# A change to a kernel

A Trainium2 kernel in Tile for eight cores. Each change is traced through the code before it is run; then its result is given, and at the end why.

## The inputs

From the reference program:

~~~python
kernel_name = 'mk_seq_postln_d1_jaxref_r8_dfd1be'
_drawn_inputs = setup_float32
def setup_float32(seed: int=0):
    np.random.seed(seed)
    _w = jnp.asarray
    def _L0_attn_setup():
        import jax, jax.numpy as jnp
        import numpy as np
        EPS = 1e-06
        def _rmsnorm(x, w):
            ms = jnp.mean(jnp.square(x), axis=-1, keepdims=True)
            return x * jax.lax.rsqrt(ms + EPS) * w
        key = jax.random.key(0)
        k1, k2, k3 = jax.random.split(key, 3)
        B, T, D = (4, 512, 128)
        d_inner = D
        x = jax.random.normal(k1, (B, T, D), dtype=jnp.float32)
        w_norm = jnp.ones((D,), dtype=jnp.float32)
        W_in = jax.random.normal(k2, (D, 3 * d_inner), dtype=jnp.float32) / np.sqrt(D)
        lambda_log = jnp.full((d_inner,), -0.5, dtype=jnp.float32)
        W_out = jax.random.normal(k3, (d_inner, D), dtype=jnp.float32) / np.sqrt(d_inner)
        return {'x': x, 'w_norm': w_norm, 'W_in': W_in, 'lambda_log': lambda_log, 'W_out': W_out}
    _L0_attn_in = _L0_attn_setup()
    def _L0_ffn_setup():
        import jax, jax.numpy as jnp
        import numpy as np
        HIDDEN = 128
        INTER = 256
        NUM_EXPERTS = 8
        TOPK = 2
        STD = 0.02
        key = jax.random.key(0)
        k1, k2, k3, k4 = jax.random.split(key, 4)
        return {'hidden_states': jax.random.normal(k1, (1, 256, HIDDEN), dtype=jnp.float32), 'w1': jax.random.normal(k2, (NUM_EXPERTS, 2 * INTER, HIDDEN), dtype=jnp.float32) * STD, 'w2': jax.random.normal(k3, (NUM_EXPERTS, HIDDEN, INTER), dtype=jnp.float32) * STD, 'router_w': jax.random.normal(k4, (NUM_EXPERTS, HIDDEN), dtype=jnp.float32) * STD}
    _L0_ffn_in = _L0_ffn_setup()
    _d = {'L0_attn_x': _L0_attn_in['x'], 'L0_attn_w_norm': _L0_attn_in['w_norm'], 'L0_attn_W_in': _L0_attn_in['W_in'], 'L0_attn_lambda_log': _L0_attn_in['lambda_log'], 'L0_attn_W_out': _L0_attn_in['W_out'], 'L0_ffn_w1': _L0_ffn_in['w1'], 'L0_ffn_w2': _L0_ffn_in['w2'], 'L0_ffn_router_w': _L0_ffn_in['router_w']}
    _x0 = _d['L0_attn_x']
    _d['L0_attn_x'] = jax.random.normal(jax.random.fold_in(jax.random.key(0), 1), (8, 1024, 128), dtype=_x0.dtype)
    del _x0
    return _d
def setup_float32(seed=0):
    import zlib
    import numpy as np
    out = dict(_drawn_inputs(seed))
    spreads = {'L0_attn_w_norm': (1.0, 0.6), 'L0_attn_lambda_log': (-0.5, 0.6)}
    factors = {'L0_ffn_w1': 8.0, 'L0_ffn_w2': 8.0, 'L0_ffn_router_w': 8.0}
    for name, (base, spread) in spreads.items():
        noise = np.random.default_rng([zlib.crc32(name.encode()), seed]).standard_normal(out[name].shape)
        drawn = base * np.exp(spread * noise) if base else spread * noise
        out[name] = jnp.asarray(drawn.astype(out[name].dtype))
    for name, factor in factors.items():
        out[name] = (out[name] * factor).astype(out[name].dtype)
    return out
def setup_inputs():
    return {k: jnp.asarray(v).astype(jnp.bfloat16) for k, v in setup_float32(0).items()}
~~~

## The kernel

This version passes the check below.

~~~python
import ml_dtypes
import numpy as np
import concourse.bass as bass
import concourse.tile as tile
from concourse import mybir
from concourse.libnrt import PhysicalAddress, get_dma_mask_from_physical, logical_to_physical_core_id
BF = mybir.dt.bfloat16
F32 = mybir.dt.float32
AF = mybir.ActivationFunctionType
OP = mybir.AluOpType
AX = mybir.AxisListType
ET = mybir.EngineType
NCH = 4
TC = 256
J = 2
P = 128
def input_shard_spec():
    return {"L0_attn_x": (("core_a", "core_b", "hbm"), None, None)}
def _route(arm, rank):
    node = getattr(arm.pa, "node_id", 0)
    tgt = int(logical_to_physical_core_id(arm.logical - rank, node))
    pa = PhysicalAddress.from_phys(tgt, node)
    return pa.pnc, pa.rid, get_dma_mask_from_physical(arm.pa.phys, tgt)
def _arrivals(arm):
    node = getattr(arm.pa, "node_id", 0)
    n = 0
    for r in range(1, 8):
        src = int(logical_to_physical_core_id(arm.logical + r, node))
        n += get_dma_mask_from_physical(src, arm.pa.phys).bit_count()
    return n
def kernel(tc, ins, outs):
    nc = tc.nc
    V, S, G, T = nc.vector, nc.scalar, nc.gpsimd, nc.tensor
    out = outs[0]
    x = ins["L0_attn_x"][0]
    PSUM = bass.MemoryType.PSUM
    cnp = np.zeros((P, P + J * 136), dtype=np.float32)
    cnp[:, :P] = np.eye(P)
    cnp[0, P:] = np.tile(np.concatenate([np.zeros(P), np.arange(8) * -4e-6]), J)
    cst_d = nc.inline_tensor(cnp.astype(ml_dtypes.bfloat16), name="cst_c")
    with (
        tc.tile_pool(name="const", bufs=1) as cst,
        tc.tile_pool(name="keep", bufs=NCH) as kp,
        tc.tile_pool(name="work", bufs=3) as wk,
        tc.tile_pool(name="sm", bufs=4) as sm,
        tc.tile_pool(name="dr", bufs=NCH, space=bass.MemoryType.DRAM) as dr,
        tc.tile_pool(name="psg", bufs=2, space=PSUM) as psg,
        tc.tile_pool(name="psy", bufs=2, space=PSUM) as psy,
        tc.tile_pool(name="pso", bufs=2, space=PSUM) as pso,
        tc.tile_pool(name="psm", bufs=2, space=PSUM) as psm,
    ):
        S.preload_act_table(AF.Gelu)
        xt = cst.tile([P, NCH, J, P], BF, name="xt")
        xv = x.rearrange("(c p j) d -> p c j d", c=NCH, p=P)
        cc_ = cst.tile([P, P + J * 136], BF, name="cc_")
        win = cst.tile([P, 384], BF, name="win")
        wn = cst.tile([P, 1], BF, name="wn")
        ll = cst.tile([P, 1], BF, name="ll")
        wout = cst.tile([P, P], BF, name="wout")
        rw = cst.tile([8, P], BF, name="rw")
        nc.sync.dma_start(xt[:, 0], xv[:, 0])
        nc.scalar.dma_start(cc_[:], cst_d[:, :])
        nc.sync.dma_start(wn[:], ins["L0_attn_w_norm"].rearrange("(p o) -> p o", o=1))
        nc.scalar.dma_start(win[:], ins["L0_attn_W_in"][:, :])
        nc.sync.dma_start(xt[:, 1:], xv[:, 1:])
        nc.scalar.dma_start(wout[:], ins["L0_attn_W_out"][:, :])
        nc.sync.dma_start(ll[:], ins["L0_attn_lambda_log"].rearrange("(p o) -> p o", o=1))
        nc.scalar.dma_start(rw[:], ins["L0_ffn_router_w"][:, :])
        w1n = cst.tile([P, 8, 4, P], BF, name="w1n")
        w2n = cst.tile([P, 8, 256], BF, name="w2n")
        w1v = ins["L0_ffn_w1"].rearrange("e (p b) d -> p e b d", p=P)
        w2v = ins["L0_ffn_w2"].rearrange("e h i -> h e i")
        for q in range(4):
            nc.sync.dma_start(w1n[:, 2 * q : 2 * q + 2], w1v[:, 2 * q : 2 * q + 2])
            if q % 2 == 0:
                nc.sync.dma_start(w2n[:, 2 * q : 2 * q + 4], w2v[:, 2 * q : 2 * q + 4])
        eye = cc_[:, :P]
        mhalf = cst.tile([P, J], F32, name="mhalf")
        G.memset(mhalf[:], -0.5)
        ones = cst.tile([1, P], BF, name="ones")
        G.memset(ones[:], 1.0)
        wins = cst.tile([P, 384], BF, name="wins")
        RX = cst.tile([P, 136], BF, name="RX")
        RXl = cst.tile([P, 8], BF, name="RXl")
        RH = cst.tile([P, 136], BF, name="RH")
        RHl = cst.tile([P, 8], BF, name="RHl")
        def setup_in():
            wnf = cst.tile([P, 1], F32, name="wnf")
            V.tensor_scalar(wnf[:], wn[:], float(np.sqrt(P)), None, OP.mult)
            V.tensor_scalar(wins[:], win[:], wnf[:], None, OP.mult)
        def setup_out():
            lt = cst.tile([P, 1], F32, name="lt")
            S.activation(lt[:], ll[:], AF.Tanh, scale=0.5)
            lq = cst.tile([P, 1], F32, name="lq")
            V.tensor_scalar(lq[:], lt[:], -0.125, -0.125, OP.mult, OP.add)
            V.tensor_scalar(RH[:, :P], wout[:], lq[:], None, OP.mult)
            V.tensor_scalar(RX[:, :P], eye, 2.0, None, OP.mult)
            rs = cst.tile([8, 1], F32, name="rws")
            V.tensor_reduce(rs[:], rw[:], axis=AX.X, op=OP.add)
            rm = cst.tile([8, 1], F32, name="rwm")
            V.tensor_scalar(rm[:], rs[:], 1.0 / P, None, OP.mult)
            rc = cst.tile([8, P], F32, name="rwc")
            V.tensor_scalar(rc[:], rw[:], rm[:], None, OP.subtract)
            hl = cst.tile([8, 2, P], BF, name="rwhl")
            V.tensor_copy(hl[:, 0], rc[:])
            V.tensor_tensor(hl[:, 1], rc[:], hl[:, 0], OP.subtract)
            pt = psm.tile([P, 16 + P], BF, name="rwp", tag="m")
            for i in range(2):
                T.transpose(pt[:, i * 8 : i * 8 + 8], hl[:, i], cc_[:8, :8])
            T.transpose(pt[:, 16:], RH[:, :P], eye)
            rT = cst.tile([P, 16 + P], BF, name="rT")
            V.tensor_copy(rT[:], pt[:])
            V.tensor_scalar(RX[:, P:], rT[:, 0:8], 2.0, None, OP.mult)
            V.tensor_scalar(RXl[:], rT[:, 8:16], 2.0, None, OP.mult)
            pw = psm.tile([P, 8], F32, name="pw", tag="m")
            T.matmul(pw[:], rT[:, 16:], rT[:, 0:8], start=True, stop=False)
            T.matmul(pw[:], rT[:, 16:], rT[:, 8:16], start=False, stop=True)
            V.tensor_copy(RH[:, P:], pw[:])
            V.tensor_tensor(RHl[:], pw[:], RH[:, P:], OP.subtract)
        WT = cst.tile([P, 8, 768], BF, name="WT")
        def weights(e):
            pw = psm.tile([P, 768], BF, name="pw", tag="m")
            for b in range(4):
                T.transpose(pw[:, b * P : (b + 1) * P], w1n[:, e, b], eye)
            for h in range(2):
                T.transpose(pw[:, 512 + h * P : 512 + (h + 1) * P], w2n[:, e, h * P : (h + 1) * P], eye)
            o1 = WT[:, e, 0:512].rearrange("d (p b) -> d p b", b=4)
            i1 = pw[:, 0:512].rearrange("d (b p) -> d p b", b=4)
            if e % 2 == 0:
                S.copy(o1, i1)
                V.tensor_copy(WT[:, e, 512:], pw[:, 512:])
            else:
                V.tensor_copy(o1, i1)
                S.copy(WT[:, e, 512:], pw[:, 512:])
        def w1T(e, gy, h):
            o = gy * 256 + h * P
            return WT[:, e, o : o + P]
        def w2T(e, h):
            return WT[:, e, 512 + h * P : 512 + (h + 1) * P]
        def inv_sqrt(dst, src, add):
            t = sm.tile([P, J], F32, name="isq")
            V.tensor_scalar(t[:], src, add, None, OP.add)
            G.tensor_tensor(dst, t[:], mhalf[:], OP.pow)
        recv = [cst.tile([P, 7, TC], BF, name=f"recv{c}") for c in range(NCH)]
        with tc.collective(
            replica_groups=[list(range(8))], shared_outs=[r[:] for r in recv], sems=NCH
        ) as cc:
            st = [dict() for _ in range(NCH)]
            def A1(c):
                ss = kp.tile([P, J], F32, name="ss")
                sq = wk.tile([P, J, P], BF, name="sq")
                S.activation(sq[:, 0], xt[:, c, 0], AF.Square, accum_out=ss[:, 0:1])
                V.scalar_tensor_tensor(sq[:, 1], xt[:, c, 1], 1.0, xt[:, c, 1], OP.mult, OP.mult, accum_out=ss[:, 1:2])
                rstd = kp.tile([P, J], F32, name="rstd")
                inv_sqrt(rstd[:], ss[:], P * 1e-6)
                st[c]["rstd"] = rstd
            def A2(c):
                rstd = st[c]["rstd"]
                xn = wk.tile([P, J, P], BF, name="xn")
                pt = psm.tile([P, 2, TC], BF, name="pt", tag="m")
                for j in range(J):
                    V.tensor_scalar(xn[:, j], xt[:, c, j], rstd[:, j : j + 1], None, OP.mult)
                    T.transpose(pt[:, 0, j * P : (j + 1) * P], xn[:, j], eye)
                for j in range(J):
                    T.transpose(pt[:, 1, j * P : (j + 1) * P], xt[:, c, j], eye)
                xnT = wk.tile([P, TC], BF, name="xnT")
                V.tensor_copy(xnT[:], pt[:, 0])
                rhs = xnT[:].rearrange("d (j p) -> d p j", j=J)
                pg = psg.tile([P, 2, TC], F32, name="pgA", tag="g")
                pv = psy.tile([P, TC], F32, name="pvA", tag="y")
                for k in range(3):
                    o = pv[:] if k == 2 else pg[:, k]
                    T.matmul(o.rearrange("e (p j) -> e p j", j=J), wins[:, k * P : (k + 1) * P], rhs,
                             start=k != 1, stop=k != 0)
                tg = wk.tile([P, 2, TC], F32, name="tg")
                S.activation(tg[:], pg[:], AF.Tanh, scale=0.5)
                gv = wk.tile([P, TC], F32, name="gv")
                S.activation(gv[:], pv[:], AF.Gelu)
                xT = kp.tile([P, TC], BF, name="xT")
                S.copy(xT[:], pt[:, 1])
                st[c].update(tg=tg, gv=gv, xT=xT)
            def A3(c):
                tg, gv = st[c]["tg"], st[c]["gv"]
                aa = kp.tile([P, TC], F32, name="aa")
                G.tensor_scalar(aa[:], tg[:, 0], 0.5, 0.5, OP.mult, OP.add)
                m1 = wk.tile([P, TC], F32, name="m1")
                V.scalar_tensor_tensor(m1[:], tg[:, 1], 1.0, gv[:], OP.add, OP.mult)
                un = kp.tile([P, TC], F32, name="un")
                V.scalar_tensor_tensor(un[:], tg[:, 0], -1.0, m1[:], OP.add, OP.mult)
                st[c].update(aa=aa, un=un)
            def B1(c):
                h = kp.tile([P, TC], BF, name="h")
                V.tensor_tensor_scan(h[:], st[c]["aa"][:], st[c]["un"][:],
                                     0.0 if c == 0 else st[c - 1]["h"][:, TC - 1 : TC], OP.mult, OP.add)
                st[c]["h"] = h
                pz = psm.tile([P, J, 136], F32, name="pz", tag="m")
                T.matmul(pz[:].rearrange("p j n -> p (j n)"), ones[:], cc_[0:1, P:], start=True, stop=False)
                hv = h[:].rearrange("e (p j) -> e j p", j=J)
                xT = st[c]["xT"]
                for j in range(J):
                    xl = xT[:, j * P : (j + 1) * P]
                    T.matmul(pz[:, j], xl, RX[:], start=False, stop=False)
                    T.matmul(pz[:, j, P:], xl, RXl[:], start=False, stop=False)
                for j in range(J):
                    T.matmul(pz[:, j], hv[:, j], RH[:], start=False, stop=False)
                    T.matmul(pz[:, j, P:], hv[:, j], RHl[:], start=False, stop=j == J - 1)
                st[c]["pz"] = pz
            def B2(c):
                pz = st[c]["pz"]
                bs = sm.tile([P, J, 6], F32, name="bs")
                mv = kp.tile([P, J, 2], F32, name="mv")
                for j in range(J):
                    V.bn_stats(bs[:, j], pz[:, j, :P])
                    V.bn_aggr(mv[:, j], bs[:, j])
                r1 = kp.tile([P, J], F32, name="r1")
                inv_sqrt(r1[:], mv[:, :, 1], 1e-5)
                st[c].update(mv=mv, r1=r1)
            def B3(c):
                pz, mv, r1 = st[c]["pz"], st[c]["mv"], st[c]["r1"]
                x1 = wk.tile([P, J, P], BF, name="x1")
                px = psm.tile([P, TC], BF, name="px", tag="m")
                for j in range(J):
                    V.tensor_scalar(x1[:, j], pz[:, j, :P], mv[:, j, 0:1], r1[:, j : j + 1], OP.subtract, OP.mult)
                    T.transpose(px[:, j * P : (j + 1) * P], x1[:, j], eye)
                l = kp.tile([P, J, 8], F32, name="l")
                V.tensor_tensor(l[:], pz[:, :, P:], r1[:].unsqueeze(2).broadcast_to([P, J, 8]), OP.mult)
                x1T = kp.tile([P, TC], BF, name="x1T")
                V.tensor_copy(x1T[:], px[:])
                st[c].update(x1T=x1T, l=l)
            def B4(c):
                l = st[c]["l"]
                bc = lambda t: t.broadcast_to([P, J, 8])
                m8 = sm.tile([P, J, 8], F32, name="m8")
                for j in range(J):
                    V.max(m8[:, j], l[:, j])
                z = sm.tile([P, J, 8], F32, name="z")
                V.tensor_tensor(z[:], l[:], bc(m8[:, :, 0:1]), OP.subtract)
                th = sm.tile([P, J, 8], F32, name="th")
                S.activation(th[:], z[:], AF.Tanh, scale=0.5)
                sel = kp.tile([P, J, 8], F32, name="sel")
                V.tensor_tensor(sel[:], l[:], bc(m8[:, :, 1:2]), OP.is_ge)
                st[c].update(th=th, sel=sel)
            def B5(c):
                th, sel = st[c]["th"], st[c]["sel"]
                den = sm.tile([P, J, 8], F32, name="den")
                V.tensor_scalar(den[:], th[:], -1.0, 1.0, OP.mult, OP.add)
                rden = sm.tile([P, J, 8], F32, name="rden")
                V.reciprocal(rden[:], den[:])
                ex = sm.tile([P, J, 8], F32, name="ex")
                V.scalar_tensor_tensor(ex[:], th[:], 1.0, rden[:], OP.add, OP.mult)
                sme = sm.tile([P, J], F32, name="sme")
                V.tensor_reduce(sme[:], ex[:], axis=AX.X, op=OP.add)
                rs = sm.tile([P, J], F32, name="rs")
                V.reciprocal(rs[:], sme[:])
                sx = sm.tile([P, J, 8], F32, name="sx")
                V.tensor_tensor(sx[:], sel[:], ex[:], OP.mult)
                cw = kp.tile([P, 8, J], BF, name="cw")
                V.tensor_tensor(cw[:].rearrange("p e j -> p j e"), sx[:], rs[:].unsqueeze(2).broadcast_to([P, J, 8]), OP.mult)
                st[c]["cw"] = cw
            def B6(c):
                cw = st[c]["cw"]
                pc = psm.tile([8 * J, P], BF, name="pc", tag="m")
                T.transpose(pc[:], cw[:].rearrange("p e j -> p (e j)"), eye)
                ct = sm.tile([8 * J, P], BF, name="ct")
                S.copy(ct[:], pc[:])
                cd = dr.tile([8 * J, P], BF, name="cd")
                nc.sync.dma_start(cd[:], ct[:])
                cbc = kp.tile([P, 8, TC], BF, name="cbc")
                nc.sync.dma_start(cbc[:].rearrange("p e t -> p (e t)"),
                                  cd[:].rearrange("a b -> (a b)").partition_broadcast(P))
                st[c]["cbc"] = cbc
            units = [(c, e) for c in range(NCH) for e in range(8)]
            us = [dict() for _ in units]
            def U_xs(i):
                c, e = units[i]
                x1T = st[c]["x1T"]
                xs = wk.tile([P, TC], BF, name="xs")
                if c == 0:
                    cb = psm.tile([P, TC], F32, name="cb", tag="m")
                    for j in range(J):
                        T.matmul(cb[:, j * P : (j + 1) * P], st[c]["cw"][:, e, j : j + 1].broadcast_to([P, P]), eye,
                                 start=j == 0, stop=j == J - 1)
                    V.tensor_tensor(xs[:], x1T[:], cb[:], OP.mult)
                elif e % 2:
                    G.tensor_tensor(xs[:], x1T[:], st[c]["cbc"][:, e], OP.mult)
                else:
                    V.tensor_tensor(xs[:], x1T[:], st[c]["cbc"][:, e], OP.mult)
                us[i]["xs"] = xs
            def U_g(i):
                c, e = units[i]
                pg = psg.tile([P, 2, TC], F32, name="pg", tag="g")
                for h in range(2):
                    T.matmul(pg[:, h], w1T(e, 0, h), st[c]["x1T"][:], start=h == 0, stop=h == 1)
                sg = wk.tile([P, 2, TC], BF, name="sg")
                S.activation(sg[:], pg[:], AF.Silu)
                us[i]["sg"] = sg
            def U_y(i):
                c, e = units[i]
                py = psy.tile([P, 2, TC], F32, name="py", tag="y")
                for h in range(2):
                    T.matmul(py[:, h], w1T(e, 1, h), us[i]["xs"][:], start=h == 0, stop=h == 1)
                us[i]["py"] = py
            def U_gg(i):
                gg = wk.tile([P, 2, TC], BF, name="gg")
                V.tensor_tensor(gg[:], us[i]["py"][:], us[i]["sg"][:], OP.mult)
                us[i]["gg"] = gg
            def U_o(i):
                c, e = units[i]
                gg = us[i]["gg"]
                if e == 0:
                    po = pso.tile([P, J, P], F32, name="po", tag="o")
                    st[c]["po"] = po
                    for j in range(J):
                        T.matmul(po[:, j], st[c]["x1T"][:, j * P : (j + 1) * P], eye, start=j == 0, stop=False)
                po = st[c]["po"]
                for j in range(J):
                    for h in range(2):
                        T.matmul(po[:, j], gg[:, h, j * P : (j + 1) * P], w2T(e, h),
                                 start=False, stop=(e == 7 and h == 1 and j == J - 1))
            def L1(c):
                po = st[c]["po"]
                bs = sm.tile([P, J, 6], F32, name="bs")
                mv = kp.tile([P, J, 2], F32, name="mv2")
                for j in range(J):
                    V.bn_stats(bs[:, j], po[:, j])
                    V.bn_aggr(mv[:, j], bs[:, j])
                r2 = kp.tile([P, J], F32, name="r2")
                inv_sqrt(r2[:], mv[:, :, 1], 1e-5)
                st[c].update(mv2=mv, r2=r2)
            def L2(c):
                po, mv, r2 = st[c]["po"], st[c]["mv2"], st[c]["r2"]
                ot = kp.tile([P, J, P], BF, name="ot")
                for j in range(J):
                    V.tensor_scalar(ot[:, j], po[:, j], mv[:, j, 0:1], r2[:, j : j + 1], OP.subtract, OP.mult)
                ov = out.rearrange("b (c p j) d -> c p b (j d)", c=NCH, p=P)[c]
                for arm in tc.SwitchCoreId([ET.Pool, ET.SP], n=128):
                    rank = arm.logical % 8
                    if rank:
                        pid, rid, mask = _route(arm, rank)
                        cc.remote_dma(
                            recv[c][:, rank - 1], ot[:].rearrange("p j d -> p (j d)"),
                            remote_sem=cc.sems[c], pid=pid, routing_id=rid, dma_engine_mask=mask,
                        )
                    else:
                        if c == 0:
                            cc.wait_entry_barrier(synchronizes=[recv[c][:]])
                        cc.wait_inc(cc.sems[c], _arrivals(arm), acquire=[recv[c][:]])
                        nc.sync.dma_start(ov[:, 0], ot[:].rearrange("p j d -> p (j d)"))
                        nc.sync.dma_start(ov[:, 1:], recv[c][:])
            A1(0)
            setup_in()
            for c in range(1, NCH):
                A1(c)
            A2(0)
            A3(0)
            setup_out()
            A2(1)
            B1(0)
            A3(1)
            A2(2)
            B2(0)
            A3(2)
            A2(3)
            A3(3)
            S.preload_act_table(AF.Silu)
            B3(0)
            weights(0)
            B4(0)
            weights(1)
            B5(0)
            B1(1)
            weights(2)
            B2(1)
            weights(3)
            B3(1)
            B4(1)
            weights(4)
            B5(1)
            B6(1)
            hooks = {}
            for c in range(NCH):
                b = 8 * c
                if c == 0:
                    hooks.setdefault(1, []).append(lambda: weights(5))
                    hooks.setdefault(2, []).append(lambda: weights(6))
                    hooks.setdefault(3, []).append(lambda: weights(7))
                if c + 2 < NCH:
                    for k, f in enumerate([B1, B2, B3, B4, B5, B6]):
                        hooks.setdefault(b + k + 1, []).append(lambda f=f, c=c: f(c + 2))
                hooks.setdefault(b + 10, []).append(lambda c=c: L1(c))
                hooks.setdefault(b + 11, []).append(lambda c=c: L2(c))
            N = len(units)
            U_xs(0)
            for i in range(N + 4):
                if i < N:
                    U_g(i)
                    if i + 1 < N:
                        U_xs(i + 1)
                    U_y(i)
                for f in hooks.get(i, []):
                    f()
                if 0 <= i - 1 < N:
                    U_gg(i - 1)
                    U_o(i - 1)
~~~

## The check

Each version is built for the chip and then run in the instruction-level simulator with its race detector on. The run must end, and the outputs must be finite and agree with the reference within bounds. A version can fail by a data race, a semaphore race, a deadlock, NaN or inf, wrong values, a read of memory that it has not written, or a refusal by the build. The simulator fills memory that was never written with NaN and refuses most reads of bytes that still belong to an earlier tile. Tile gives a tile its slot at its first write; tiles of one tag take their slots in the order in which the code first writes them, while other ready work may be reordered; a deadlock over slots is found when the kernel is built. The race detector takes semaphore waits and drains, with what follows from them, as order. Queue order serves between TensorE's matmuls and transposes, except in the row-tile case below; on another engine it does not order a compute instruction's write after an earlier compute instruction's read, whatever the distance. It also counts as data races, when nothing orders them, two engines on one PSUM bank and 32-partition quadrant, reads included; two matmuls from different row tiles of one tiling mode into one bank and quadrant; and two Pool instructions in which different Q7 cores both read or both write the same 16 partitions, the cores being counted from each operand's start partition. A wait on an engine's compute instruction covers its earlier compute instructions. Most reads of SBUF or PSUM bytes last written under another tensor's name are refused, padding included.

## Change 1, to the kernel above

~~~diff
--- before.py
+++ after.py
@@ -49,7 +49,6 @@
         tc.tile_pool(name="pso", bufs=2, space=PSUM) as pso,
         tc.tile_pool(name="psm", bufs=2, space=PSUM) as psm,
     ):
-        S.preload_act_table(AF.Gelu)
         xt = cst.tile([P, NCH, J, P], BF, name="xt")
         xv = x.rearrange("(c p j) d -> p c j d", c=NCH, p=P)
         cc_ = cst.tile([P, P + J * 136], BF, name="cc_")
@@ -60,23 +59,21 @@
         rw = cst.tile([8, P], BF, name="rw")
         nc.sync.dma_start(xt[:, 0], xv[:, 0])
         nc.scalar.dma_start(cc_[:], cst_d[:, :])
+        nc.sync.dma_start(win[:], ins["L0_attn_W_in"][:, :])
         nc.sync.dma_start(wn[:], ins["L0_attn_w_norm"].rearrange("(p o) -> p o", o=1))
-        nc.scalar.dma_start(win[:], ins["L0_attn_W_in"][:, :])
         nc.sync.dma_start(xt[:, 1:], xv[:, 1:])
-        nc.scalar.dma_start(wout[:], ins["L0_attn_W_out"][:, :])
+        nc.sync.dma_start(rw[:], ins["L0_ffn_router_w"][:, :])
         nc.sync.dma_start(ll[:], ins["L0_attn_lambda_log"].rearrange("(p o) -> p o", o=1))
-        nc.scalar.dma_start(rw[:], ins["L0_ffn_router_w"][:, :])
+        nc.sync.dma_start(wout[:], ins["L0_attn_W_out"][:, :])
         w1n = cst.tile([P, 8, 4, P], BF, name="w1n")
         w2n = cst.tile([P, 8, 256], BF, name="w2n")
-        w1v = ins["L0_ffn_w1"].rearrange("e (p b) d -> p e b d", p=P)
+        w1v = ins["L0_ffn_w1"].rearrange("e (b p) d -> p e b d", p=P)
         w2v = ins["L0_ffn_w2"].rearrange("e h i -> h e i")
         for q in range(4):
             nc.sync.dma_start(w1n[:, 2 * q : 2 * q + 2], w1v[:, 2 * q : 2 * q + 2])
             if q % 2 == 0:
                 nc.sync.dma_start(w2n[:, 2 * q : 2 * q + 4], w2v[:, 2 * q : 2 * q + 4])
         eye = cc_[:, :P]
-        mhalf = cst.tile([P, J], F32, name="mhalf")
-        G.memset(mhalf[:], -0.5)
         ones = cst.tile([1, P], BF, name="ones")
         G.memset(ones[:], 1.0)
         wins = cst.tile([P, 384], BF, name="wins")
@@ -84,102 +81,112 @@
         RXl = cst.tile([P, 8], BF, name="RXl")
         RH = cst.tile([P, 136], BF, name="RH")
         RHl = cst.tile([P, 8], BF, name="RHl")
+        su = {}
         def setup_in():
             wnf = cst.tile([P, 1], F32, name="wnf")
             V.tensor_scalar(wnf[:], wn[:], float(np.sqrt(P)), None, OP.mult)
             V.tensor_scalar(wins[:], win[:], wnf[:], None, OP.mult)
-        def setup_out():
+        def setup_a():
+            G.tensor_scalar(RX[:, :P], eye, 2.0, None, OP.mult)
+            rj = cst.tile([8, P], F32, name="rwj")
+            rm = cst.tile([8, 1], F32, name="rwm")
+            S.activation(rj[:], rw[:], AF.Copy, scale=1.0 / P, accum_out=rm[:])
+            rc = cst.tile([8, P], F32, name="rwc")
+            G.tensor_scalar(rc[:], rw[:], rm[:], None, OP.subtract)
+            hl = cst.tile([8, 2, P], BF, name="rwhl")
+            G.tensor_copy(hl[:, 0], rc[:])
+            G.tensor_tensor(hl[:, 1], rc[:], hl[:, 0], OP.subtract)
             lt = cst.tile([P, 1], F32, name="lt")
             S.activation(lt[:], ll[:], AF.Tanh, scale=0.5)
             lq = cst.tile([P, 1], F32, name="lq")
             V.tensor_scalar(lq[:], lt[:], -0.125, -0.125, OP.mult, OP.add)
             V.tensor_scalar(RH[:, :P], wout[:], lq[:], None, OP.mult)
-            V.tensor_scalar(RX[:, :P], eye, 2.0, None, OP.mult)
-            rs = cst.tile([8, 1], F32, name="rws")
-            V.tensor_reduce(rs[:], rw[:], axis=AX.X, op=OP.add)
-            rm = cst.tile([8, 1], F32, name="rwm")
-            V.tensor_scalar(rm[:], rs[:], 1.0 / P, None, OP.mult)
-            rc = cst.tile([8, P], F32, name="rwc")
-            V.tensor_scalar(rc[:], rw[:], rm[:], None, OP.subtract)
-            hl = cst.tile([8, 2, P], BF, name="rwhl")
-            V.tensor_copy(hl[:, 0], rc[:])
-            V.tensor_tensor(hl[:, 1], rc[:], hl[:, 0], OP.subtract)
+            su["hl"] = hl
+        def setup_b():
+            hl = su["hl"]
             pt = psm.tile([P, 16 + P], BF, name="rwp", tag="m")
             for i in range(2):
                 T.transpose(pt[:, i * 8 : i * 8 + 8], hl[:, i], cc_[:8, :8])
             T.transpose(pt[:, 16:], RH[:, :P], eye)
             rT = cst.tile([P, 16 + P], BF, name="rT")
             V.tensor_copy(rT[:], pt[:])
-            V.tensor_scalar(RX[:, P:], rT[:, 0:8], 2.0, None, OP.mult)
-            V.tensor_scalar(RXl[:], rT[:, 8:16], 2.0, None, OP.mult)
+            su["rT"] = rT
+        def setup_c():
+            rT = su["rT"]
+            G.tensor_scalar(RX[:, P:], rT[:, 0:8], 2.0, None, OP.mult)
+            G.tensor_scalar(RXl[:], rT[:, 8:16], 2.0, None, OP.mult)
             pw = psm.tile([P, 8], F32, name="pw", tag="m")
             T.matmul(pw[:], rT[:, 16:], rT[:, 0:8], start=True, stop=False)
             T.matmul(pw[:], rT[:, 16:], rT[:, 8:16], start=False, stop=True)
             V.tensor_copy(RH[:, P:], pw[:])
             V.tensor_tensor(RHl[:], pw[:], RH[:, P:], OP.subtract)
         WT = cst.tile([P, 8, 768], BF, name="WT")
-        def weights(e):
+        def weights(e, eng=None):
             pw = psm.tile([P, 768], BF, name="pw", tag="m")
             for b in range(4):
                 T.transpose(pw[:, b * P : (b + 1) * P], w1n[:, e, b], eye)
             for h in range(2):
                 T.transpose(pw[:, 512 + h * P : 512 + (h + 1) * P], w2n[:, e, h * P : (h + 1) * P], eye)
-            o1 = WT[:, e, 0:512].rearrange("d (p b) -> d p b", b=4)
-            i1 = pw[:, 0:512].rearrange("d (b p) -> d p b", b=4)
-            if e % 2 == 0:
-                S.copy(o1, i1)
-                V.tensor_copy(WT[:, e, 512:], pw[:, 512:])
+            if eng is V:
+                V.tensor_copy(WT[:, e], pw[:])
             else:
-                V.tensor_copy(o1, i1)
-                S.copy(WT[:, e, 512:], pw[:, 512:])
+                S.copy(WT[:, e], pw[:])
         def w1T(e, gy, h):
             o = gy * 256 + h * P
             return WT[:, e, o : o + P]
         def w2T(e, h):
             return WT[:, e, 512 + h * P : 512 + (h + 1) * P]
         def inv_sqrt(dst, src, add):
-            t = sm.tile([P, J], F32, name="isq")
-            V.tensor_scalar(t[:], src, add, None, OP.add)
-            G.tensor_tensor(dst, t[:], mhalf[:], OP.pow)
+            G.tensor_scalar(dst, src, add, -0.5, OP.add, OP.pow)
         recv = [cst.tile([P, 7, TC], BF, name=f"recv{c}") for c in range(NCH)]
         with tc.collective(
             replica_groups=[list(range(8))], shared_outs=[r[:] for r in recv], sems=NCH
         ) as cc:
             st = [dict() for _ in range(NCH)]
-            def A1(c):
-                ss = kp.tile([P, J], F32, name="ss")
-                sq = wk.tile([P, J, P], BF, name="sq")
-                S.activation(sq[:, 0], xt[:, c, 0], AF.Square, accum_out=ss[:, 0:1])
-                V.scalar_tensor_tensor(sq[:, 1], xt[:, c, 1], 1.0, xt[:, c, 1], OP.mult, OP.mult, accum_out=ss[:, 1:2])
-                rstd = kp.tile([P, J], F32, name="rstd")
-                inv_sqrt(rstd[:], ss[:], P * 1e-6)
-                st[c]["rstd"] = rstd
-            def A2(c):
-                rstd = st[c]["rstd"]
-                xn = wk.tile([P, J, P], BF, name="xn")
+            ss_ = cst.tile([P, NCH, J], F32, name="ss_")
+            rstd_ = cst.tile([P, NCH, J], F32, name="rstd_")
+            def sumsq(c, eng):
+                for j in range(J):
+                    sq = wk.tile([P, P], BF, name="sq")
+                    if eng is V:
+                        V.scalar_tensor_tensor(sq[:], xt[:, c, j], 1.0, xt[:, c, j], OP.mult, OP.mult,
+                                               accum_out=ss_[:, c, j : j + 1])
+                    else:
+                        S.activation(sq[:], xt[:, c, j], AF.Square, accum_out=ss_[:, c, j : j + 1])
+            def rst(c, n=1):
+                inv_sqrt(rstd_[:, c : c + n], ss_[:, c : c + n], P * 1e-6)
+            def xnorm(c, eng):
+                xn = kp.tile([P, J, P], BF, name="xn")
+                for j in range(J):
+                    eng.tensor_scalar(xn[:, j], xt[:, c, j], rstd_[:, c, j : j + 1], None, OP.mult)
+                st[c]["xn"] = xn
+            def xtr(c):
                 pt = psm.tile([P, 2, TC], BF, name="pt", tag="m")
                 for j in range(J):
-                    V.tensor_scalar(xn[:, j], xt[:, c, j], rstd[:, j : j + 1], None, OP.mult)
-                    T.transpose(pt[:, 0, j * P : (j + 1) * P], xn[:, j], eye)
+                    T.transpose(pt[:, 0, j * P : (j + 1) * P], st[c]["xn"][:, j], eye)
                 for j in range(J):
                     T.transpose(pt[:, 1, j * P : (j + 1) * P], xt[:, c, j], eye)
-                xnT = wk.tile([P, TC], BF, name="xnT")
+                xnT = kp.tile([P, TC], BF, name="xnT")
                 V.tensor_copy(xnT[:], pt[:, 0])
-                rhs = xnT[:].rearrange("d (j p) -> d p j", j=J)
+                st[c].update(xnT=xnT, pt=pt)
+            def proj(c):
+                rhs = st[c]["xnT"][:].rearrange("d (j p) -> d p j", j=J)
                 pg = psg.tile([P, 2, TC], F32, name="pgA", tag="g")
                 pv = psy.tile([P, TC], F32, name="pvA", tag="y")
                 for k in range(3):
                     o = pv[:] if k == 2 else pg[:, k]
                     T.matmul(o.rearrange("e (p j) -> e p j", j=J), wins[:, k * P : (k + 1) * P], rhs,
                              start=k != 1, stop=k != 0)
-                tg = wk.tile([P, 2, TC], F32, name="tg")
+                tg = kp.tile([P, 2, TC], F32, name="tg")
                 S.activation(tg[:], pg[:], AF.Tanh, scale=0.5)
-                gv = wk.tile([P, TC], F32, name="gv")
+                gv = kp.tile([P, TC], F32, name="gv")
                 S.activation(gv[:], pv[:], AF.Gelu)
+                st[c].update(tg=tg, gv=gv)
+            def xTcopy(c):
                 xT = kp.tile([P, TC], BF, name="xT")
-                S.copy(xT[:], pt[:, 1])
-                st[c].update(tg=tg, gv=gv, xT=xT)
-            def A3(c):
+                S.copy(xT[:], st[c]["pt"][:, 1])
+                st[c]["xT"] = xT
+            def gates(c):
                 tg, gv = st[c]["tg"], st[c]["gv"]
                 aa = kp.tile([P, TC], F32, name="aa")
                 G.tensor_scalar(aa[:], tg[:, 0], 0.5, 0.5, OP.mult, OP.add)
@@ -188,60 +195,75 @@
                 un = kp.tile([P, TC], F32, name="un")
                 V.scalar_tensor_tensor(un[:], tg[:, 0], -1.0, m1[:], OP.add, OP.mult)
                 st[c].update(aa=aa, un=un)
-            def B1(c):
+            def B_scan(c):
                 h = kp.tile([P, TC], BF, name="h")
                 V.tensor_tensor_scan(h[:], st[c]["aa"][:], st[c]["un"][:],
                                      0.0 if c == 0 else st[c - 1]["h"][:, TC - 1 : TC], OP.mult, OP.add)
                 st[c]["h"] = h
+            def B_zx(c):
                 pz = psm.tile([P, J, 136], F32, name="pz", tag="m")
                 T.matmul(pz[:].rearrange("p j n -> p (j n)"), ones[:], cc_[0:1, P:], start=True, stop=False)
-                hv = h[:].rearrange("e (p j) -> e j p", j=J)
-                xT = st[c]["xT"]
-                for j in range(J):
-                    xl = xT[:, j * P : (j + 1) * P]
+                for j in range(J):
+                    xl = st[c]["xT"][:, j * P : (j + 1) * P]
                     T.matmul(pz[:, j], xl, RX[:], start=False, stop=False)
                     T.matmul(pz[:, j, P:], xl, RXl[:], start=False, stop=False)
+                st[c]["pz"] = pz
+            def B_z(c):
+                pz = st[c]["pz"]
+                hv = st[c]["h"][:].rearrange("e (p j) -> e j p", j=J)
                 for j in range(J):
                     T.matmul(pz[:, j], hv[:, j], RH[:], start=False, stop=False)
                     T.matmul(pz[:, j, P:], hv[:, j], RHl[:], start=False, stop=j == J - 1)
-                st[c]["pz"] = pz
-            def B2(c):
-                pz = st[c]["pz"]
+            def ln(c, src, k):
                 bs = sm.tile([P, J, 6], F32, name="bs")
-                mv = kp.tile([P, J, 2], F32, name="mv")
-                for j in range(J):
-                    V.bn_stats(bs[:, j], pz[:, j, :P])
+                mv = kp.tile([P, J, 2], F32, name="mv" + k)
+                for j in range(J):
+                    V.bn_stats(bs[:, j], src[:, j, :P])
+                for j in range(J):
                     V.bn_aggr(mv[:, j], bs[:, j])
-                r1 = kp.tile([P, J], F32, name="r1")
-                inv_sqrt(r1[:], mv[:, :, 1], 1e-5)
-                st[c].update(mv=mv, r1=r1)
-            def B3(c):
-                pz, mv, r1 = st[c]["pz"], st[c]["mv"], st[c]["r1"]
-                x1 = wk.tile([P, J, P], BF, name="x1")
+                r = kp.tile([P, J], F32, name="r" + k)
+                inv_sqrt(r[:], mv[:, :, 1], 1e-5)
+                st[c].update({"mv" + k: mv, "r" + k: r})
+            def norm(c, src, k, dst, engs):
+                mv, r = st[c]["mv" + k], st[c]["r" + k]
+                if S in engs:
+                    nm = sm.tile([P, J], F32, name="nm")
+                    V.scalar_tensor_tensor(nm[:], mv[:, :, 0], -1.0, r[:], OP.mult, OP.mult)
+                for j in range(J):
+                    if engs[j] is S:
+                        S.activation(dst[:, j], src[:, j, :P], AF.Identity, scale=r[:, j : j + 1], bias=nm[:, j : j + 1])
+                    else:
+                        V.tensor_scalar(dst[:, j], src[:, j, :P], mv[:, j, 0:1], r[:, j : j + 1], OP.subtract, OP.mult)
+            def B_ln(c):
+                ln(c, st[c]["pz"], "1")
+            def B_norm(c):
+                x1 = kp.tile([P, J, P], BF, name="x1")
+                l = kp.tile([P, J, 8], F32, name="l")
+                norm(c, st[c]["pz"], "1", x1, [S, V] if c == 0 else [S, S])
+                V.tensor_tensor(l[:], st[c]["pz"][:, :, P:], st[c]["r1"][:].unsqueeze(2).broadcast_to([P, J, 8]), OP.mult)
+                st[c].update(x1=x1, l=l)
+            def B_x1T(c):
                 px = psm.tile([P, TC], BF, name="px", tag="m")
                 for j in range(J):
-                    V.tensor_scalar(x1[:, j], pz[:, j, :P], mv[:, j, 0:1], r1[:, j : j + 1], OP.subtract, OP.mult)
-                    T.transpose(px[:, j * P : (j + 1) * P], x1[:, j], eye)
-                l = kp.tile([P, J, 8], F32, name="l")
-                V.tensor_tensor(l[:], pz[:, :, P:], r1[:].unsqueeze(2).broadcast_to([P, J, 8]), OP.mult)
+                    T.transpose(px[:, j * P : (j + 1) * P], st[c]["x1"][:, j], eye)
                 x1T = kp.tile([P, TC], BF, name="x1T")
                 V.tensor_copy(x1T[:], px[:])
-                st[c].update(x1T=x1T, l=l)
-            def B4(c):
+                st[c]["x1T"] = x1T
+            bc = lambda t: t.broadcast_to([P, J, 8])
+            def B_r1(c):
                 l = st[c]["l"]
-                bc = lambda t: t.broadcast_to([P, J, 8])
-                m8 = sm.tile([P, J, 8], F32, name="m8")
+                m8 = kp.tile([P, J, 8], F32, name="m8")
                 for j in range(J):
                     V.max(m8[:, j], l[:, j])
                 z = sm.tile([P, J, 8], F32, name="z")
                 V.tensor_tensor(z[:], l[:], bc(m8[:, :, 0:1]), OP.subtract)
-                th = sm.tile([P, J, 8], F32, name="th")
+                th = kp.tile([P, J, 8], F32, name="th")
                 S.activation(th[:], z[:], AF.Tanh, scale=0.5)
-                sel = kp.tile([P, J, 8], F32, name="sel")
+                st[c].update(th=th, m8=m8)
+            def B_r2(c):
+                th, l, m8 = st[c]["th"], st[c]["l"], st[c]["m8"]
+                sel = sm.tile([P, J, 8], F32, name="sel")
                 V.tensor_tensor(sel[:], l[:], bc(m8[:, :, 1:2]), OP.is_ge)
-                st[c].update(th=th, sel=sel)
-            def B5(c):
-                th, sel = st[c]["th"], st[c]["sel"]
                 den = sm.tile([P, J, 8], F32, name="den")
                 V.tensor_scalar(den[:], th[:], -1.0, 1.0, OP.mult, OP.add)
                 rden = sm.tile([P, J, 8], F32, name="rden")
@@ -257,10 +279,9 @@
                 cw = kp.tile([P, 8, J], BF, name="cw")
                 V.tensor_tensor(cw[:].rearrange("p e j -> p j e"), sx[:], rs[:].unsqueeze(2).broadcast_to([P, J, 8]), OP.mult)
                 st[c]["cw"] = cw
-            def B6(c):
-                cw = st[c]["cw"]
+            def B_ct(c):
                 pc = psm.tile([8 * J, P], BF, name="pc", tag="m")
-                T.transpose(pc[:], cw[:].rearrange("p e j -> p (e j)"), eye)
+                T.transpose(pc[:], st[c]["cw"][:].rearrange("p e j -> p (e j)"), eye)
                 ct = sm.tile([8 * J, P], BF, name="ct")
                 S.copy(ct[:], pc[:])
                 cd = dr.tile([8 * J, P], BF, name="cd")
@@ -270,6 +291,7 @@
                                   cd[:].rearrange("a b -> (a b)").partition_broadcast(P))
                 st[c]["cbc"] = cbc
             units = [(c, e) for c in range(NCH) for e in range(8)]
+            N = len(units)
             us = [dict() for _ in units]
             def U_xs(i):
                 c, e = units[i]
@@ -281,17 +303,15 @@
                         T.matmul(cb[:, j * P : (j + 1) * P], st[c]["cw"][:, e, j : j + 1].broadcast_to([P, P]), eye,
                                  start=j == 0, stop=j == J - 1)
                     V.tensor_tensor(xs[:], x1T[:], cb[:], OP.mult)
-                elif e % 2:
+                else:
                     G.tensor_tensor(xs[:], x1T[:], st[c]["cbc"][:, e], OP.mult)
-                else:
-                    V.tensor_tensor(xs[:], x1T[:], st[c]["cbc"][:, e], OP.mult)
                 us[i]["xs"] = xs
             def U_g(i):
                 c, e = units[i]
                 pg = psg.tile([P, 2, TC], F32, name="pg", tag="g")
                 for h in range(2):
                     T.matmul(pg[:, h], w1T(e, 0, h), st[c]["x1T"][:], start=h == 0, stop=h == 1)
-                sg = wk.tile([P, 2, TC], BF, name="sg")
+                sg = wk.tile([P, 2, TC], BF, name="sg", bufs=4)
                 S.activation(sg[:], pg[:], AF.Silu)
                 us[i]["sg"] = sg
             def U_y(i):
@@ -299,10 +319,8 @@
                 py = psy.tile([P, 2, TC], F32, name="py", tag="y")
                 for h in range(2):
                     T.matmul(py[:, h], w1T(e, 1, h), us[i]["xs"][:], start=h == 0, stop=h == 1)
-                us[i]["py"] = py
-            def U_gg(i):
                 gg = wk.tile([P, 2, TC], BF, name="gg")
-                V.tensor_tensor(gg[:], us[i]["py"][:], us[i]["sg"][:], OP.mult)
+                V.tensor_tensor(gg[:], py[:], us[i]["sg"][:], OP.mult)
                 us[i]["gg"] = gg
             def U_o(i):
                 c, e = units[i]
@@ -317,21 +335,14 @@
                     for h in range(2):
                         T.matmul(po[:, j], gg[:, h, j * P : (j + 1) * P], w2T(e, h),
                                  start=False, stop=(e == 7 and h == 1 and j == J - 1))
-            def L1(c):
-                po = st[c]["po"]
-                bs = sm.tile([P, J, 6], F32, name="bs")
-                mv = kp.tile([P, J, 2], F32, name="mv2")
-                for j in range(J):
-                    V.bn_stats(bs[:, j], po[:, j])
-                    V.bn_aggr(mv[:, j], bs[:, j])
-                r2 = kp.tile([P, J], F32, name="r2")
-                inv_sqrt(r2[:], mv[:, :, 1], 1e-5)
-                st[c].update(mv2=mv, r2=r2)
-            def L2(c):
-                po, mv, r2 = st[c]["po"], st[c]["mv2"], st[c]["r2"]
+            def L_ln(c):
+                ln(c, st[c]["po"], "2")
+            def L_norm(c):
                 ot = kp.tile([P, J, P], BF, name="ot")
-                for j in range(J):
-                    V.tensor_scalar(ot[:, j], po[:, j], mv[:, j, 0:1], r2[:, j : j + 1], OP.subtract, OP.mult)
+                norm(c, st[c]["po"], "2", ot, [S, V] if c == NCH - 1 else [S, S])
+                st[c]["ot"] = ot
+            def L_send(c):
+                ot = st[c]["ot"]
                 ov = out.rearrange("b (c p j) d -> c p b (j d)", c=NCH, p=P)[c]
                 for arm in tc.SwitchCoreId([ET.Pool, ET.SP], n=128):
                     rank = arm.logical % 8
@@ -347,58 +358,85 @@
                         cc.wait_inc(cc.sems[c], _arrivals(arm), acquire=[recv[c][:]])
                         nc.sync.dma_start(ov[:, 0], ot[:].rearrange("p j d -> p (j d)"))
                         nc.sync.dma_start(ov[:, 1:], recv[c][:])
-            A1(0)
-            setup_in()
-            for c in range(1, NCH):
-                A1(c)
-            A2(0)
-            A3(0)
-            setup_out()
-            A2(1)
-            B1(0)
-            A3(1)
-            A2(2)
-            B2(0)
-            A3(2)
-            A2(3)
-            A3(3)
-            S.preload_act_table(AF.Silu)
-            B3(0)
-            weights(0)
-            B4(0)
-            weights(1)
-            B5(0)
-            B1(1)
-            weights(2)
-            B2(1)
-            weights(3)
-            B3(1)
-            B4(1)
-            weights(4)
-            B5(1)
-            B6(1)
-            hooks = {}
-            for c in range(NCH):
-                b = 8 * c
-                if c == 0:
-                    hooks.setdefault(1, []).append(lambda: weights(5))
-                    hooks.setdefault(2, []).append(lambda: weights(6))
-                    hooks.setdefault(3, []).append(lambda: weights(7))
-                if c + 2 < NCH:
-                    for k, f in enumerate([B1, B2, B3, B4, B5, B6]):
-                        hooks.setdefault(b + k + 1, []).append(lambda f=f, c=c: f(c + 2))
-                hooks.setdefault(b + 10, []).append(lambda c=c: L1(c))
-                hooks.setdefault(b + 11, []).append(lambda c=c: L2(c))
-            N = len(units)
-            U_xs(0)
-            for i in range(N + 4):
-                if i < N:
-                    U_g(i)
-                    if i + 1 < N:
-                        U_xs(i + 1)
-                    U_y(i)
-                for f in hooks.get(i, []):
-                    f()
-                if 0 <= i - 1 < N:
-                    U_gg(i - 1)
-                    U_o(i - 1)
+            with tc.manual_schedule(engines={ET.PE, ET.Activation, ET.DVE, ET.Pool}):
+                S.preload_act_table(AF.Gelu)
+                sumsq(0, V)
+                rst(0)
+                setup_in()
+                xnorm(0, V)
+                xtr(0)
+                proj(0)
+                sumsq(1, V)
+                rst(1)
+                xTcopy(0)
+                setup_a()
+                gates(0)
+                B_scan(0)
+                xnorm(1, V)
+                xtr(1)
+                setup_b()
+                setup_c()
+                sumsq(2, S)
+                sumsq(3, S)
+                rst(2, 2)
+                B_zx(0)
+                B_z(0)
+                proj(1)
+                B_ln(0)
+                xTcopy(1)
+                gates(1)
+                xnorm(2, G)
+                xnorm(3, G)
+                B_norm(0)
+                xtr(2)
+                B_x1T(0)
+                B_r1(0)
+                proj(2)
+                xTcopy(2)
+                weights(0)
+                B_r2(0)
+                xtr(3)
+                proj(3)
+                xTcopy(3)
+                U_xs(0)
+                weights(1)
+                S.preload_act_table(AF.Silu)
+                U_g(0)
+                U_xs(1)
+                U_g(1)
+                hooks = [[] for _ in range(N + 8)]
+                def hook(i, f, *a):
+                    hooks[i].append((f, a))
+                BS = [B_scan, B_zx, B_z, B_ln, B_norm, B_x1T, B_r1, B_r2, B_ct]
+                hook(0, weights, 2, None)
+                hook(1, weights, 3, V)
+                hook(2, weights, 4, None)
+                hook(3, weights, 5, None)
+                hook(4, weights, 6, None)
+                hook(5, weights, 7, None)
+                for k, (f, d) in enumerate([(B_scan, 0), (B_zx, 0), (B_z, 0), (B_ln, 1), (B_norm, 2), (B_x1T, 2), (B_r1, 2), (B_r2, 3), (B_ct, 3)]):
+                    hook(d, f, 1)
+                hook(4, gates, 2)
+                hook(5, gates, 3)
+                for c in range(2, NCH):
+                    b = 8 * (c - 2) + 6
+                    for f, d in [(B_scan, 0), (B_zx, 1), (B_z, 1), (B_ln, 2), (B_norm, 3), (B_x1T, 4), (B_r1, 4), (B_r2, 5), (B_ct, 6)]:
+                        hook(b + d, f, c)
+                for c in range(NCH):
+                    hook(8 * c + 9, L_ln, c)
+                    hook(8 * c + 10, L_norm, c)
+                    hook(8 * c + 11, L_send, c)
+                for i in range(N + 4):
+                    if i + 2 < N:
+                        if units[i + 2][0] == 0:
+                            U_xs(i + 2)
+                    if i < N:
+                        U_y(i)
+                        if i + 2 < N:
+                            U_g(i + 2)
+                            if units[i + 2][0] != 0:
+                                U_xs(i + 2)
+                    for f, a in hooks[i]:
+                        f(*a)
+                    if 0 <= i - 1 < N:
+                        U_o(i - 1)
~~~

### Trace

1. Hunks in order.
   - Gelu preload: moved into the scheduled block.
   - Loads: win, rw and wout move to the sync queue. `w1v` becomes `"e (b p) d -> p e b d"`.
   - `mhalf` is removed.
   - setup_out is split into setup_a, setup_b and setup_c, with some work moved to Pool and ScalarE.
   - `weights(e, eng)` makes one copy of [P, 768] into `WT[:, e]`.
   - inv_sqrt becomes one Pool tensor_scalar (add, pow).
   - A1, A2 and A3 become sumsq, rst, xnorm, xtr, proj, xTcopy and gates. `ss_` and `rstd_` live in the const pool.
   - B1 to B6 are split finer. ln and norm are shared, and norm has a ScalarE Identity path.
   - U_xs for c > 0 is always on Pool. sg gets 4 buffers. U_gg is folded into U_y.
   - L1 and L2 become L_ln, L_norm and L_send.
   - The driver sits in `tc.manual_schedule` with U_g run two units ahead and a new hook table.

2. Loads and the w1 layout. Before, partition p and block b held row 4p+b, and the copy out of PSUM interleaved them. Now the row is 128b+p, the transpose of block b fills columns `b * P : (b + 1) * P`, and the copy is straight, so column o of WT is row o. `w1T` reads `o = gy * 256 + h * P`, which agrees: rows 0..255 are the gate half, 256..511 the other.

3. Does removing `mhalf` leave a reader? Its only use was in inv_sqrt, whose new line is `G.tensor_scalar(dst, src, add, -0.5, OP.add, OP.pow)`, i.e. (src+add)^-0.5 as before. Operands are `ss_`, `mv`, `rstd_` and r tiles, all in SBUF, so the rule that GpSimd cannot touch PSUM is kept. Shapes match: rst(2,2) has [P,2,2] on both sides.

4. Setup split. RX[:, :P] is written in setup_a and RX[:, P:] in setup_c; RXl, RH and RHl are complete by the end of setup_c. B_zx(0) and B_z(0) stand after setup_c. The Copy with scale 1/128 and `accum_out=rm[:]` gives the row mean that the reduce and scaling gave. rT is SBUF, so the Pool reads of it are legal. `hl` crosses through `su`. Nothing is read early here.

5. PSUM space and tag "m" (two slots) in the prologue, followed in code order. Four pools times two banks make 8.
   - pt(0) takes one slot, pt(1) the other; xTcopy(0) releases pt(0) before setup_b writes rwp.
   - rwp is read at once by `V.tensor_copy(rT[:], pt[:])`, then pw follows, then pz(0).
   - pz(0) and pt(1) are now both live. No further m tile comes until xtr(2), and xTcopy(1) and B_norm(0) both stand before it.
   - px(0), then weights(0), then pt(3), cb(0) and weights(1) each find a slot whose readers are earlier in the code.
   No slot cycle arises in the prologue.

6. Tags "g", "y" and "o" and the SBUF rings in the loop. pg(i+2) needs pg(i), whose Silu stands in U_g(i), two units earlier. py is read by the gg multiply in the same U_y. xs holds units i, i+1 and i+2 at most, with 3 slots; sg the same, with 4. po(c+2) is first written at i=8c+17, and L_norm(c) is at 8c+10. These rings suffice.

7. Unit operands: which writer stands before each reader? After the prologue the weights calls made are `weights(0)` and `weights(1)`, which fill `WT[:, 0]` and `WT[:, 1]`. U_g(0) reads WT[:, 0] and U_g(1) reads WT[:, 1], both after their copies.

8. First loop trip, i=0, in the printed order: U_xs(2); U_y(0), which reads WT[:, 0, 256:512]; then `if i + 2 < N: U_g(i + 2)`, so U_g(2). That runs `T.matmul(pg[:, h], w1T(e, 0, h), ...)` with e=2, reading WT[:, 2, 0:256]. Only afterwards comes `for f, a in hooks[i]: f(*a)`, whose first entry at 0 is `hook(0, weights, 2, None)`. Is there another writer of WT[:, 2]? The only writes to WT are the two copies in weights, each to `WT[:, e]`. No memset covers the tile. So U_g(2) names bytes that no earlier instruction wrote.

9. Could dependency tracking turn the order round? Reads and writes are tracked in the order traced. The later copy into WT[:, 2] therefore becomes a write after the read and must wait for U_g(2). Scheduling cannot put it first. WT already has its slot from weights(0), so the read does not fail for lack of a slot; it meets a part of the const tile that was never filled.

10. Later trips. i=1: U_g(3) before `hook(1, weights, 3, V)`. i=2: U_g(4) before weights(4). This continues to i=5 with U_g(7) before weights(7). From i=6, U_g(8) is c=1, e=0, and all experts are present. U_y(2) at i=2 and U_o(2) at i=3 come after weights(2). The fault is thus six gate projections of chunk 0, each one trip early. In the old driver U_g(i) ran at trip i, with weights(5) hooked at 1 and units 5 to 7 covered in time; running two ahead took that margin away.

11. B chain and hooks. B_x1T(1) and B_ct(1) run at i=2 and 3; U_g(8) and U_xs(8) run at i=6. For c=2, b=6: B_x1T at 10, B_ct at 12; unit 16 is reached at i=14. pz(1) lives from hook 0 to hook 2, leaving one m slot for cb and pw in turn. L_ln(3) at 33 follows U_o(31) at 32, and L_send(3) at 35 is the last trip. These hold.

12. PSUM sharing in norm: ScalarE and VectorE read one bank of pz or po. The tiles are tracked per bank, which serializes two engines, so no collision follows. L_send keeps its semaphore lines: the barrier at c=0 and the wait with `_arrivals(arm)` are unchanged.

13. Weighing: the one fault is certain on every schedule. U_g(2) loads weights from WT[:, 2, 0:256] before the first write of those bytes. No build refusal, slot cycle or race was found ahead of it. The never-written bytes hold NaN in the simulator, so a report phrased as NaN out of pg or Silu is the near alternative. The first event is nevertheless the read of unwritten memory. The forecast is a failure of that kind.

Verdict before the run: it reads memory that it has not written, or goes out of bounds (chance of passing: 3 in 100).

### Result

The version was refused by the build.

~~~text
AssertionError: tensor_scalar on nc.gpsimd: op0=add and op1=pow must each be one of bypass, add, subtract, mult, max, min, is_equal, is_gt, is_ge, is_le, is_lt, the Pool engine's TENSOR_SCALAR op set (neuron-cc: NCC_IXCG966 "Instruction engine check failed (Pool)"; a bit-vector op pair is a Vector-engine-only form there, NCC_IBIR766). not_equal and the bit-vector ops run on nc.vector.tensor_scalar; divide, pow, mod and abs_max on neither engine's tensor_scalar
~~~

## Trying a fix

The message refuses a Pool tensor_scalar with op0=add and op1=pow. Its list of Pool operators contains add but not pow. Change 1 set this off with `G.tensor_scalar(dst, src, add, -0.5, OP.add, OP.pow)` in `inv_sqrt`, first reached by `rst(0)`; every rst and `ln` call shares it. The passing kernel took the power with a Pool tensor_tensor against `mhalf`. A repair must supply that tile and form again; the add can stay on Pool. `rst(2, 2)` passes [P, 2, 2] operands, so it needs one call per chunk to match `mhalf` of [P, J]. No other printed Pool tensor_scalar uses pow. The refusal came before the fault of step 8 could show: `U_g(2)` to `U_g(7)` precede their weights calls. Each call must come before its U_g.

~~~diff
--- before.py
+++ after.py
@@ -75,4 +75,6 @@
                 nc.sync.dma_start(w2n[:, 2 * q : 2 * q + 4], w2v[:, 2 * q : 2 * q + 4])
         eye = cc_[:, :P]
+        mhalf = cst.tile([P, J], F32, name="mhalf")
+        G.memset(mhalf[:], -0.5)
         ones = cst.tile([1, P], BF, name="ones")
         G.memset(ones[:], 1.0)
@@ -138,5 +140,7 @@
             return WT[:, e, 512 + h * P : 512 + (h + 1) * P]
         def inv_sqrt(dst, src, add):
-            G.tensor_scalar(dst, src, add, -0.5, OP.add, OP.pow)
+            t = sm.tile([P, J], F32, name="isq")
+            G.tensor_scalar(t[:], src, add, None, OP.add)
+            G.tensor_tensor(dst, t[:], mhalf[:], OP.pow)
         recv = [cst.tile([P, 7, TC], BF, name=f"recv{c}") for c in range(NCH)]
         with tc.collective(
@@ -155,5 +159,6 @@
                         S.activation(sq[:], xt[:, c, j], AF.Square, accum_out=ss_[:, c, j : j + 1])
             def rst(c, n=1):
-                inv_sqrt(rstd_[:, c : c + n], ss_[:, c : c + n], P * 1e-6)
+                for k in range(c, c + n):
+                    inv_sqrt(rstd_[:, k], ss_[:, k], P * 1e-6)
             def xnorm(c, eng):
                 xn = kp.tile([P, J, P], BF, name="xn")
@@ -409,10 +414,4 @@
                     hooks[i].append((f, a))
                 BS = [B_scan, B_zx, B_z, B_ln, B_norm, B_x1T, B_r1, B_r2, B_ct]
-                hook(0, weights, 2, None)
-                hook(1, weights, 3, V)
-                hook(2, weights, 4, None)
-                hook(3, weights, 5, None)
-                hook(4, weights, 6, None)
-                hook(5, weights, 7, None)
                 for k, (f, d) in enumerate([(B_scan, 0), (B_zx, 0), (B_z, 0), (B_ln, 1), (B_norm, 2), (B_x1T, 2), (B_r1, 2), (B_r2, 3), (B_ct, 3)]):
                     hook(d, f, 1)
@@ -431,4 +430,5 @@
                         if units[i + 2][0] == 0:
                             U_xs(i + 2)
+                            weights(i + 2, V if i == 1 else None)
                     if i < N:
                         U_y(i)
~~~

The Pool add stands alone and pow returns to the form that already passed. Trips 0 to 5 now fill experts 2 to 7 just before `U_g(i + 2)`. The new `isq` ring has four slots, each read by the next instruction. Each `pw` and `cb` is read at once, so one m slot serves while `pz` of chunk 1 holds the other. The remaining risk is another refusal or race in the moved Pool and ScalarE work that the first refusal hid. Chance of passing: 75 in 100.

The patched version passed the check.

The run confirms that the patched version passes; it was not run on a chip. The patch cures the fault: no Pool tensor_scalar asks for pow, and the values stay the same. It gives up the single-instruction power. The call `rst(2, 2)` stays, but now makes one `inv_sqrt` call per chunk; a wider `mhalf` and `isq` would have kept it to one. Nor must a repair use the `mhalf` form, as the text before the run says: the Trainium skill's page "ScalarE: Activation LUTs" names VectorE's reciprocal followed by a `Sqrt` ACTIVATE for the same function. That form was not tried here. The moved `weights` calls were not tested alone, so the run does not prove step 8's fault.

## Why change 1 failed

The build checks each op of a Pool tensor_scalar against that engine's set. The deciding rule comes from the message: it places pow "on neither engine's tensor_scalar", so moving the line to VectorE would not have helped. Before the change `inv_sqrt` kept within the rule: its tensor_scalar held only the add, on VectorE, and pow stood in a Pool tensor_tensor with a tile of -0.5.

On a chip. The build refuses this version, so no program exists and nothing reaches a chip.

The trace in hindsight. Step 3 went wrong. It checked the memory of the operands, the shapes and the algebra, and never asked whether pow is legal in a Pool tensor_scalar. The printed code gave a hint: the passing kernel kept a whole tile `mhalf` only to run pow through `G.tensor_tensor`, though a scalar -0.5 would have been shorter. Step 13's "No build refusal" rested on that gap; its "one fault" and its ranking of the read as the first event fell with it.

The fault that steps 7 to 10 describe stands on the code: U_g(i+2) at trip i precedes the hooked weights(i+2) for i = 0 to 5, and no other line writes those parts of WT. No run showed that fault by itself. The patched version lacks it: weights(i+2) stands in trip i ahead of U_g(i+2).

The last clause of step 10 is wrong about the reason. Running two ahead did not by itself take the margin away: with weights(2) to weights(4) in the prologue and weights(5) to weights(7) hooked at 1, 2 and 3, as in the old driver, U_g(5) to U_g(7) at trips 3, 4 and 5 would still have found their weights. The change also moved those calls to hooks 0 to 5, and the two moves together make the fault.

To carry over. When a change folds two instructions into one tensor_scalar, check each op against the set that its engine accepts for that instruction, as well as operand memory and shape. A form that went through tensor_tensor with a constant tile may have been there because the scalar form is refused.
